# A change to a kernel

A Trainium2 kernel in Tile. Each change is traced through the code before it is run; then its result is given, and at the end why.

## The inputs

From the reference program:

~~~python
kernel_name = 'mk_adaln_ffn_d2_seqx_r4_fc2c5a'
~~~

The reference program's inputs, by name, type and shape:

~~~text
x: float32 [128, 64, 256]
cond_1024: float32 [128, 256]
L0_cond_W: float32 [256, 512]
L0_cond_b: float32 [256]
L0_cond_alpha: float32 [256]
L0_ffn_clip_x: float32 [1]
L0_ffn_clip_down: float32 [1]
L0_ffn_w_gate: float32 [704, 256]
L0_ffn_w_up: float32 [704, 256]
L0_ffn_w_down: float32 [256, 704]
L1_cond_w_q: float32 [256, 256]
L1_cond_b_q: float32 [256]
L1_cond_w_k: float32 [256, 256]
L1_cond_b_k: float32 [256]
L1_cond_w_v: float32 [256, 256]
L1_cond_b_v: float32 [256]
L1_cond_w_o: float32 [256, 256]
L1_cond_b_o: float32 [256]
L1_cond_w_f1: float32 [256, 1024]
L1_cond_b_f1: float32 [1024]
L1_cond_w_f2: float32 [1024, 256]
L1_cond_b_f2: float32 [256]
L1_cond_w_ada: float32 [256, 1536]
L1_cond_b_ada: float32 [1536]
L1_ffn_weight: float32 [256, 256]
L1_ffn_bias: float32 [256]
~~~

## The kernel

This version passes the check below. Parts that the changes do not touch are left out, as marked.

~~~python
import math
from contextlib import ExitStack, nullcontext
import numpy as np
import concourse.bass as bass
import concourse.tile as tile
from concourse import mybir
from concourse.masks import make_identity
from concourse._compat import with_exitstack
F32 = mybir.dt.float32
F32R = mybir.dt.float32r
BF16 = mybir.dt.bfloat16
I8 = mybir.dt.int8
F8 = mybir.dt.float8e4
AF = mybir.ActivationFunctionType
ALU = mybir.AluOpType
AX = mybir.AxisListType
PSUM = bass.MemoryType.PSUM
DRAM = bass.MemoryType.DRAM
P = 128
B, T, D = 128, 64, 256
NT = B * T
NTILE = NT // P
IF = 704
FF = 1024
H, HD = 16, 16
HV = HD + 1
QMAX = 127.0
EPS = 1e-7
EPS2 = EPS * EPS
TINY = 1e-15
ARTANH = (1.0 / 7.0, 1.0 / 5.0, 1.0 / 3.0)
TANH = (-17.0 / 315.0, 2.0 / 15.0, -1.0 / 3.0)
MAX_T = float(np.float32(1.0 - 1e-5))
R = 0.5 * math.log((1.0 + MAX_T) / (1.0 - MAX_T))
MAGIC = 12582912.0
GN = 4 * P
NG = NT // GN
AR = 8
TS = 4
CFG = {'rnd': 'S', 'ef': 8, 'fill': {'x1a': 'V', 'mod0': 'V'}, 'hold': [3, 0], 'mk': 2, 'raw': 1, 'mv': 6, 'xs': 3, 'la': 3, 'sb': 7, 'qks': 'GGGG', 'deq': 'VV', 'first': 1000, 'hb': 2, 'q_h': 'P', 'q_x1': 'P', 'q_xr': 'P', 'q_ot': 'P', 'q_out': 'P', 'q_ada': 'P', 'room': [[0.3, 0.3, 0.55], [0.5, 0.4, 0.2]], 'qv': 64, 'p1': 'GVGVGVGV', 'x1': 3, 'u1': 16, 'u2': 6, 'qkv': 2, 'sq': 1, 'uT1': 2, 'uT2': 2, 'qM': 2, 'kT': 2, 'e': 4, 'oT': 1, 'yT': 1, 'hq': 2, 'hl': 2, 'xr': 1, 'ot': 2, 'ada00': 2, 'ada02': 2, 'ada10': 2, 'ada12': 4, 'dn': 1, 'qk': 2, 'sc': 2, 'ao': 1, 'ml': 1, 'fp': 1, 'mod0': 'GGGV', 'mod1': 'VVVV', 'sqm0': 'SSSS', 'sqm1': 'SSSS', 'su0': 'VVVV', 'su1': 'VGVG', 'q8': 'GGGGGG', 'hqc': 'SSSVVV', 'qm': 'SSSS', 'x1a': 'GV', 'gate0': 'GGGG', 'gate1': 'GGGG', 'yb': 'GG', 'va': 'GGGG', 'sqt': 'SSSS', 'sqg': 'SSSS', 'sqo': 'SSVS', 'f2e': 'SSSS', 'early': 0, 'q8f': 'VVVVVV', 'hqf': 'SSSVVV', 'fl': 1, 'un': 2, 'jsu': 1, 'LA': 5, 'LM': 3, 'tl': 6, 'ord': 1, 'xt': 3, 'q_xt': 'P'}
GT = 4
NGR = NTILE // GT
TURN = 1800
RANK = {"front.q8": 910, "front.cast": 539, "front.mm": -718, "front.x1": -1305, "front.add": 174, "store.x1": 0, "a.turn": -1220, "a.hi": -1577, "a.lo": 495, "a.qkv": 46, "a.qkvcopy": -917, "a.sq": 2253, "a.nh": -44, "chain.h": -8170, "a.qk": -90, "a.va": -90, "a.turnq": -90, "a.qm": -1178, "a.kt": -1474, "a.sc": -90, "a.e": -877, "a.av": -90, "a.raw": -1338, "a.o": 3284, "a.turno": 1011, "a.ot": -3468, "a.wo": 975, "a.proj": -2819, "m.turn": 987, "m.hi": -123, "m.lo": -2161, "m.mm": 1726, "m.dot": -468, "m.copy": 301, "m.a": -355, "f.max": -10889, "f.q": 4682, "f.rnd": -1889, "f.deq": 4033, "f.turn": 167, "f.yt": 4664, "f.mm": 507, "load.ot": 10015, "f.add": -588, "store.out": -58, "x2n": 2724, "own": 641, "load.xt": -636, "chain.su": 4117, "chain.full": -5861, "chain.cf": -1389, "chain.ln": -2069, "chain.tail": -2513, "stats1": 1067, "stats2": 339, "load.mod0": -1252, "load.mod1": -208, "mod0.0": -3294, "mod0.1": -93, "mod0.2": 398, "mod0.3": -712, "mod1.0": 1137, "mod1.1": 2275, "mod1.2": -5509, "mod1.3": 1054, "sqm0": 2326, "sqm1": -1277, "clip0": -1974, "clip1": -1974, "sqt0": 462, "sqt1": -162, "gate0": -1900, "gate1": 755, "sqg0": -808, "sqg1": 4262, "xdot.a": -1630, "xdot.m": 1293, "load.h": -5461, "load.x": 0, "a.sqo": 76, "load.gate0": 3865, "load.gate1": 3539, "comb.a": 708, "comb.m": -2849}
LA, LM = CFG["LA"], CFG["LM"]
def _beta(a, b):
    return math.exp(math.lgamma(a) + math.lgamma(b) - math.lgamma(a + b))
RATIO = _beta(HD / 2, 0.5) / _beta(D / 2, 0.5)
def bc_in(ap, n):
    return ap.unsqueeze(2).broadcast_to((ap.shape[0], ap.shape[1], n))
def bc_out(ap, n):
    return ap.unsqueeze(1).broadcast_to((ap.shape[0], n, ap.shape[1]))
@with_exitstack
def tile_kernel(ctx, tc, a, out):
    nc = tc.nc
    V, S, G_, PE = nc.vector, nc.scalar, nc.gpsimd, nc.tensor
    dma = nc.sync.dma_start
    x_tok = a["x"].rearrange("b t d -> (b t) d").rearrange("(n p) d -> p n d", p=P)
    out_tok = out.rearrange("b t d -> (b t) d").rearrange("(n p) d -> p n d", p=P)
    const = ctx.enter_context(tc.tile_pool(name="const", bufs=1))
    dram = ctx.enter_context(tc.tile_pool(name="dram", bufs=1, space=DRAM))
    ada_d = dram.tile([B, AR, 6 * D], F32, name="ada_d")
    h_d = dram.tile([NG, 5, P, GN], F32, name="h_d")
    hr_d = dram.tile([NG // 2, P, GN], F32, name="hr_d")
    x1_d = dram.tile([P, NTILE, D], F32, name="x1_d")
    ident = const.tile([P, P], F32, name="ident")
    make_identity(nc, ident)
    def turn(dst, src):
        PE.transpose(dst, src, ident[: src.shape[0], : src.shape[0]])
    ones = const.tile([P, P], F32, name="ones")
    V.memset(ones, 1.0)
    ones3 = const.tile([P, 3, P], BF16, name="ones3")
    V.memset(ones3, 0.0)
    for n in range(3):
        V.memset(ones3[32 * n : 32 * n + 3, n, :], 1.0)
    mhead = const.tile([P, 4], F32, name="mhead")
    V.tensor_reduce(mhead, ident.rearrange("p (j v d) -> p v j d", v=4, d=HD), AX.XY, ALU.add)
    wt = ctx.enter_context(tc.tile_pool(name="wt", bufs=1))
    wqkv = wt.tile([P, 2, 2, 3 * D], F32R, name="wqkv")
    wm = wt.tile([P, 2, 2, 2 * D], F32R, name="wm")
    wo = wt.tile([P, 2, D], F32, name="wo")
    wfT = wt.tile([P, 2, D], F32, name="wfT")
    wdT = wt.tile([P, 6, D], BF16, name="wdT")
    bo = wt.tile([P, D], F32, name="bo")
    bf2 = wt.tile([P, D], F32, name="bf2")
    bb2 = wt.tile([P, 1], F32, name="bb2")
    rows3 = wt.tile([P, 2 * D], BF16, name="rows3")
    V.memset(rows3, 0.0)
    sdh = wt.tile([P, D], F32, name="sdh")
    cu = wt.tile([P, 1], F32, name="cu")
    ep = ctx.enter_context(tc.tile_pool(name="ep", bufs=1))
    def split(dst, src):
        hi, lo = dst
        S.copy(hi, src)
        G_.tensor_tensor(lo, src, hi.bitcast(F32), ALU.subtract)
    def pmax(pool, ps, dst, src):
        pt = ps.tile([P, 512], F32, name="pt", tag="pt")
        turn(pt[:1, :P], src)
        m = pool.tile([1, 1], F32, name="pmx", tag="pmx", bufs=2)
        V.tensor_reduce(m, pt[:1, :P], AX.X, ALU.max)
        pt = ps.tile([P, 512], F32, name="pt", tag="pt")
        PE.matmul(pt[:, :1], lhsT=ones[:1, :], rhs=m, start=True, stop=True)
        V.tensor_copy(dst, pt[:, :1])
    with ExitStack() as l0:
        fpool = l0.enter_context(tc.tile_pool(name="ffn0", bufs=1, side="right"))
        wgT = fpool.tile([P, 2, IF], BF16, name="wgT")
        wuT = fpool.tile([P, 2, IF], BF16, name="wuT")
        s_g = fpool.tile([P, 6], F32, name="s_g")
        s_u = fpool.tile([P, 6], F32, name="s_u")
        sd_bc = fpool.tile([P, D], F32, name="sd_bc")
        sx = fpool.tile([P, 1], F32, name="sx")
        sig = fpool.tile([P, 2], F32, name="sig")
        sgx = fpool.tile([P, 6], F32, name="sgx")
        sux = fpool.tile([P, 6], F32, name="sux")
        am = fpool.tile([P, 6, NG], F32, name="am")
        am1 = fpool.tile([P, 2], F32, name="am1")
        hs_ = l0.enter_context(ExitStack())
        hpool = hs_.enter_context(tc.tile_pool(name="hs", bufs=1, side="right"))
        with ExitStack() as sc_:
            hsT = hpool.tile([P, 2, T, B], F32, name="hsT")
            hmax = hpool.tile([P, T], F32, name="hmax")
            setup = sc_.enter_context(tc.tile_pool(name="setup", bufs=1))
            wk = sc_.enter_context(tc.tile_pool(name="scan", bufs=3))
            ps_t = sc_.enter_context(tc.tile_pool(name="ps_t", bufs=3, space=PSUM))
            ps_z = sc_.enter_context(tc.tile_pool(name="ps_z", bufs=2, space=PSUM))
            WT = setup.tile([P, 4, D], F32, name="WT")
            dma(out=WT, in_=a["c_WT"].rearrange("(k p) n -> p k n", p=P))
            h0T = setup.tile([P, 2, B], F32, name="h0T")
            dma(out=h0T, in_=a["condT"].rearrange("(c p) b -> p c b", p=P))
            alpha = setup.tile([P, 2], F32, name="alpha")
            dma(out=alpha, in_=a["c_alphaT"])
            leak = setup.tile([P, 2], F32, name="leak")
# ... lines 133 to 135 left out
            def load_x(n):
                t = wk.tile([P, 2, TS * B], F32, name="xt", tag="xt", bufs=3)
                dma(out=t, in_=xT[:, :, n * TS * B : (n + 1) * TS * B])
                xts.append(t)
            load_x(0)
            def split3(src, n_, e):
                out = []
                for i in range(3):
                    part = setup.tile([n_, src.shape[1]], BF16, name=f"s3p{i}", tag=f"s3p{n_}{src.shape[1]}{i}")
                    e.tensor_copy(part, src)
                    if i < 2:
                        e.tensor_tensor(src, src, part, ALU.subtract)
                    out.append(part)
                return out
            gate3 = setup.tile([P, D], BF16, name="gate3")
            V.memset(gate3, 0.0)
            ones4 = setup.tile([P, TS * B], BF16, name="ones4")
            V.memset(ones4, 1.0)
            def to_rows3(parts, dst):
                for i, part in enumerate(parts):
                    for n in range(part.shape[0]):
                        r = n // 2 * 32 + i
                        dma(out=dst[r : r + 1, n % 2 * D : (n % 2 + 1) * D], in_=part[n : n + 1, :])
            cb = setup.tile([1, D], F32, name="cb")
            dma(out=cb, in_=a["c_b"].partition_broadcast(1))
            to_rows3(split3(cb, 1, V), gate3)
            load_x(1)
            def mx_scale(sc, rc, src):
                V.tensor_reduce(sc, src.rearrange("p (n k) -> p n k", k=32), AX.X, ALU.max,
                                apply_absolute_value=True)
                V.tensor_scalar(sc, sc, 1.0 / 7.5, 1e-30, ALU.mult, ALU.max)
                V.reciprocal(rc, sc)
            def mx_round(q8, t):
                V.tensor_scalar(q8, t, 2.0 ** -6, 2.0 ** -27, ALU.mult, ALU.subtract, saturate=False)
            def bank():
                return ps_t.tile([P, 512], F32, name="pt", tag="pt")
            def stage(shape, src):
                t = setup.tile(shape, F32, name="st", tag="stage", bufs=3)
                dma(out=t, in_=src)
                return t
            def stage2(shape, src):
                t = setup.tile(shape, F32, name="st2", tag="stage2", bufs=2)
                dma(out=t, in_=src)
                return t
            def quant_rows(w, scale):
                V.tensor_reduce(scale, w, AX.X, ALU.max, apply_absolute_value=True)
                V.tensor_scalar(scale, scale, 1.0 / QMAX, None, ALU.mult)
                inv = setup.tile([P, 1], F32, name="winv", tag="winv", bufs=4)
                V.reciprocal(inv, scale)
                G_.tensor_scalar(w, w, inv, MAGIC, ALU.mult, ALU.add)
                G_.tensor_scalar(w, w, -MAGIC, 1.0, ALU.add, ALU.mult)
            def pieces():
                clips = setup.tile([P, 2], F32, name="clips")
# ... lines 189 to 192 left out
                for w, sc, dst in ((a["w_gate"], s_g, wgT), (a["w_up"], s_u, wuT)):
                    wn = setup.tile([P, 6, D], F32, name="wn", tag="stage", bufs=3)
# ... lines 195 to 197 left out
                    for j in range(6):
                        quant_rows(wn[:, j, :], sc[:, j : j + 1])
                        yield 0.5, 0, 0
                    for j in range(6):
                        pt = bank()
                        for c in range(2):
                            turn(pt[:, c * P : (c + 1) * P], wn[:, j, c * P : (c + 1) * P])
                        k = P if j < 5 else 64
                        S.copy(dst[:, :, j * P : j * P + k], pt[:, :D].rearrange("p (c n) -> p c n", c=2)[:, :, :k])
                        yield 0, 0.3, 0.25
                wnd = stage([P, 2, IF], a["w_down"].rearrange("(c p) k -> p c k", p=P))
                sd = setup.tile([P, 2], F32, name="sd")
# ... lines 210 to 212 left out
                for j in range(6):
                    pt = bank()
                    k = P if j < 5 else 64
                    for c in range(2):
                        turn(pt[:k, c * P : (c + 1) * P], wnd[:, c, j * P : j * P + k])
# ... lines 218 to 225 left out
                for c in range(2):
                    diag = setup.tile([P, P], F32, name="diag", tag="diag", bufs=2)
                    G_.tensor_scalar(diag, ident, sd[:, c : c + 1], 0.0, ALU.mult, ALU.add)
                    PE.matmul(pt[:, c * P : (c + 1) * P], lhsT=ones, rhs=diag, start=True, stop=True)
                S.copy(sd_bc, pt[:, :D])
# ... lines 231 to 234 left out
                r4 = setup.tile([4, D], F32, name="r4")
                for j, key in enumerate(("b_q", "b_k", "b_v", "f_b")):
                    dma(out=r4[j : j + 1, :], in_=a[key].partition_broadcast(1))
                to_rows3(split3(r4, 4, G_), rows3)
                for n, key in enumerate(("w_q", "w_k", "w_v")):
                    st = stage([P, 2, D], a[key].rearrange("(c p) k -> p c k", p=P))
                    sl = slice(n * D, (n + 1) * D)
                    for c in range(2):
                        split((wqkv[:, 0, c, sl], wqkv[:, 1, c, sl]), st[:, c, :])
                        yield 0, 0.35, 0
                st = stage([P, 2, D], a["f_w"].rearrange("(c p) k -> p c k", p=P))
                wsc = setup.tile([P, 2, 16], F32, name="wsc")
# ... lines 247 to 251 left out
                w8 = setup.tile([P, 2 * D], F8, name="w8")
# ... lines 253 to 263 left out
            def products():
                for w in range(2):
                    st = stage2([P, 2, 3 * D], a["w_ada"].rearrange("(c p) k -> p c k", p=P)[:, :, w * 3 * D : (w + 1) * 3 * D])
                    ba = setup.tile([P, 3 * D], F32, name="ba", tag="ba", bufs=2)
# ... lines 268 to 281 left out
                b1T = setup.tile([P, 8], F32, name="b1T")
# ... lines 283 to 285 left out
                r2 = setup.tile([1, 2 * D], F32, name="r2")
                for w, s_ in ((0, s1), (1, s2)):
# ... lines 288 to 293 left out
                    gst = setup.tile([P, 2, D], F32, name="gst", tag="gst", bufs=2)
# ... lines 295 to 310 left out
                bsq = setup.tile([P, 8], F32, name="bsq")
                bs1 = setup.tile([P, 1], F32, name="bs1")
# ... lines 313 to 318 left out
            for i in range(4):
                va = ep.tile([P, H, 2, HV], F32, name=f"va{i}", tag=f"va{i}", bufs=1)
                G_.memset(va, 0.0)
                for s in range(2):
                    G_.memset(va[s * T : (s + 1) * T, :, s, HD:HV], 1.0)
                vas.append(va)
            todo, left = [products(), pieces()], [[0.0] * 3] * 2
            pgs = {}
            def z_first(i):
                st = slice(i * B, (i + 1) * B)
                for c in range(2):
                    for k in range(2):
                        PE.matmul(pgs[0][c][:, st], lhsT=WT[:, 2 + k, c * P : (c + 1) * P], rhs=xts[0][:, k, st],
                                  start=(i == 0 and k == 0), stop=False, skip_group_check=True)
            def z_parts(n):
                pgs[n] = [ps_z.tile([P, TS * B], F32, name=f"pg{c}", tag=f"pg{c}") for c in range(2)]
                for c in range(2):
                    sl = slice(c * P, (c + 1) * P)
                    PE.matmul(pgs[n][c], lhsT=gate3[:, sl], rhs=ones4, start=True, stop=False)
                    for k in range(2):
                        PE.matmul(pgs[n][c], lhsT=WT[:, 2 + k, sl], rhs=xts[n][:, k, :],
                                  start=False, stop=(k == 1))
                        yield
            pgs[0] = [ps_z.tile([P, TS * B], F32, name=f"pg{c}", tag=f"pg{c}") for c in range(2)]
            z_first(0)
            for n in range(T // TS):
# ... lines 345 to 347 left out
                pg = pgs[n]
                ahead = z_parts(n + 1) if n + 1 < T // TS else iter(())
                for i in range(TS):
                    t = n * TS + i
                    st = slice(i * B, (i + 1) * B)
                    z = xt[:, :, st]
                    hp = h0T if t == 0 else hsT[:, :, t - 1, :]
                    for k in range(2):
                        for c in range(2):
# ... lines 357 to 362 left out
                    for c in range(2):
                        gate = wk.tile([P, B], F32, name="gate", tag=f"gate{c}", bufs=2)
                        S.activation(gate, pg[c][:, st], AF.Sigmoid)
                        with tc.issue_after(lv.ins) if c else nullcontext():
                            V.tensor_tensor(gate, gate, z[:, c, :], ALU.mult)
                        lv = V.scalar_tensor_tensor(gate, hp[:, c, :], leak[:, c : c + 1], gate, ALU.mult, ALU.add)
                        ls = S.activation(hsT[:, c, t, :], gate, AF.Tanh)
                    V.tensor_reduce(hmax[:, t : t + 1], hsT[:, :, t, :], AX.XY, ALU.max,
                                    apply_absolute_value=True)
                    with tc.issue_after(lv.ins), tc.issue_after(ls.ins), tc.issue_after(lp.ins):
                        if n == 0 and i + 1 < TS:
                            z_first(i + 1)
# ... lines 375 to 390 left out
            hm = setup.tile([P, 2], F32, name="hm")
            V.tensor_reduce(hm[:, 0:1], hmax, AX.X, ALU.max)
            pmax(setup, ps_t, hm[:, 1:2], hm[:, 0:1])
            V.tensor_scalar(sx, hm[:, 1:2], sig[:, 0:1], 1.0 / QMAX, ALU.mult, ALU.mult)
            isx = hpool.tile([P, 1], F32, name="isx")
# ... lines 396 to 398 left out
        xpool = l0.enter_context(tc.tile_pool(name="xq", bufs=1))
        xqT = xpool.tile([P, 2, NT], BF16, name="xqT")
        fw = l0.enter_context(tc.tile_pool(name="fw", bufs=3))
        xp = hs_.enter_context(tc.tile_pool(name="xp", bufs=3))
        NBB = 8
        for b0 in range(0, B, NBB):
            for c in range(2):
                q8 = xp.tile([P, NBB, T], I8, name="q8", tag="q8")
                src = hsT[:, c, :, b0 : b0 + NBB].rearrange("p t b -> p b t")
                if b0 < CFG["qv"]:
                    V.tensor_scalar(q8, src, isx, None, ALU.mult)
                else:
                    G_.tensor_scalar(q8, src, isx, 0.0, ALU.mult, ALU.add)
                q8f = q8.rearrange("p b t -> p (b t)")
                dst = xqT[:, c, b0 * T : (b0 + NBB) * T]
                if c == 0:
                    V.tensor_copy(dst, q8f)
                else:
                    S.copy(dst, q8f)
        hs_.close()
        ps_a = l0.enter_context(tc.tile_pool(name="ps_a", bufs=3, space=PSUM))
        ps_t = l0.enter_context(tc.tile_pool(name="ps_t2", bufs=1, space=PSUM))
        cnt, silu = [0], []
        def h_chunk(pg, pu, j, at, dst):
            sil = fw.tile([P, GN], F32, name="sil", tag="sil")
            silu.append(S.activation(sil, pg, AF.Silu, scale=sgx[:, j : j + 1]))
            hv = fw.tile([P, GN], F32, name="hv", tag="hv", bufs=6)
            cnt[0] += 1
            if CFG["p1"][cnt[0] % 8] == "G":
                uv = fw.tile([P, GN], F32, name="uv", tag="uv")
                S.activation(uv, pu, AF.Copy, scale=sux[:, j : j + 1])
                G_.tensor_tensor(hv, uv, sil, ALU.mult)
            else:
                V.scalar_tensor_tensor(hv, pu, sux[:, j : j + 1], sil, ALU.mult, ALU.mult)
            V.tensor_reduce(am[:, j, at : at + 1], hv, AX.X, ALU.max, apply_absolute_value=True)
            dma(out=dst, in_=hv)
        V.memset(am, 0.0)
        for tb in range(NG):
            sl = slice(tb * GN, (tb + 1) * GN)
            for j in range(5):
                pg = ps_a.tile([P, GN], F32, name="pgate", tag="pgate")
                pu = ps_a.tile([P, GN], F32, name="pup", tag="pup")
# ... lines 441 to 445 left out
            if tb % 2:
                pg = ps_a.tile([P, GN], F32, name="pgate", tag="pgate")
                pu = ps_a.tile([P, GN], F32, name="pup", tag="pup")
                for ps, w in ((pg, wgT), (pu, wuT)):
                    for c in range(2):
                        for q in range(2):
                            s2 = slice((tb - 1 + q) * GN, (tb + q) * GN)
                            PE.matmul(ps[q * 64 : (q + 1) * 64], lhsT=w[:, c, 640:IF], rhs=xqT[:, c, s2],
                                      start=(c == 0), stop=(c == 1))
                h_chunk(pg, pu, 5, tb, hr_d[tb // 2])
        V.tensor_reduce(am1[:, 0:1], am, AX.XY, ALU.max)
        pmax(fpool, ps_t, am1[:, 1:2], am1[:, 0:1])
        sh = fpool.tile([P, 1], F32, name="sh")
# ... lines 459 to 462 left out
def fused(ctx, tc, a, out_tok, x_tok, L):
    nc = tc.nc
    V, S, G_, PE = nc.vector, nc.scalar, nc.gpsimd, nc.tensor
    dma = nc.sync.dma_start
    with tc.issue_after(L["silu"][-1].ins):
        S.preload_act_table_set("natural_log_exp_and_others")
    wqkv, wm, wo, wfT, wdT = (L[k] for k in ("wqkv", "wm", "wo", "wfT", "wdT"))
    bo, bf2, bb2, rows3, sdh, cu = (L[k] for k in ("bo", "bf2", "bb2", "rows3", "sdh", "cu"))
    ones, ones3, mhead, turn = (L[k] for k in ("ones", "ones3", "mhead", "turn"))
    ada_d, h_d, hr_d, x1_d = (L[k] for k in ("ada_d", "h_d", "hr_d", "x1_d"))
    mx_scale, mx_round, ep, vas = (L[k] for k in ("mx_scale", "mx_round", "ep", "vas"))
    pl = ctx.enter_context(tc.tile_pool(name="fp", bufs=2))
    ps = ctx.enter_context(tc.tile_pool(name="fps", bufs=1, space=PSUM))
    one = ones[:, 0:1]
    len_pow = 4 * GT
    nhalf = ep.tile([P, len_pow], F32, name="nhalf", tag="nhalf", bufs=1)
    G_.memset(nhalf, -0.5)
    PASSES = ((0, 0), (1, 0), (0, 1))
    ENG = {"V": V, "G": G_, "S": S}
    Q = {"P": nc.sync, "S": S, "G": G_}
    def move(key, out, in_):
        Q[CFG["q_" + key]].dma_start(out=out, in_=in_)
    at = [0]
    turn_ = [-LA]
    base = tc.cur_priority + 4000
    def step(name):
        tc.cur_priority = base + (turn_[0] + LA) * TURN + RANK[name]
    def mk(name, n=2 * GT, bufs=CFG["mk"]):
        return pl.tile([P, n], F32, name=name, tag=name, bufs=bufs)
    class Pairs:
        def __init__(self, tag):
            self.t = [big(tag, [P, 2, D]) for _ in range(GT // 2)]
        def __getitem__(self, g):
            return self.t[g // 2][:, g % 2, :]
    def pick(key, g):
        es = CFG[key]
        if at[0] < CFG["ef"]:
            es = CFG["fill"].get(key, es)
        return es[g % len(es)]
    def bank(tag):
        return ps.tile([P, 512], F32, name=tag, tag=tag, bufs=CFG[tag])
    def big(tag, shape, dt=F32):
        return pl.tile(shape, dt, name=tag, tag=tag, bufs=CFG[tag])
    def square_sum(e, tag, src, acc):
        junk = pl.tile([P, D], BF16, name="junk", tag=f"junk{tag}{e}", bufs=1)
        if e == "S":
            S.activation(junk, src, AF.Square, accum_out=acc)
        else:
            V.scalar_tensor_tensor(junk, src, 1.0, src, ALU.mult, ALU.mult, accum_out=acc)
    def scale(e, dst, src, by):
        if e == "S":
            S.activation(dst, src, AF.Copy, scale=by)
        elif e == "V":
            V.tensor_scalar(dst, src, by, None, ALU.mult)
        else:
            G_.tensor_scalar(dst, src, by, 0.0, ALU.mult, ALU.add)
    def series(p, z, cs):
        V.scalar_tensor_tensor(p, z, cs[1] / cs[0], z, ALU.add, ALU.mult)
        V.scalar_tensor_tensor(p, p, cs[2] / cs[0], z, ALU.add, ALU.mult)
    def rsqrt(dst, src, tag):
        if src.shape[1] <= len_pow:
            G_.tensor_tensor(dst, src, nhalf[:, : src.shape[1]], ALU.pow)
            return
        t = pl.tile(list(src.shape), F32, name="rs", tag=f"rs{tag}", bufs=1)
        S.activation(dst, src, AF.Ln)
        S.activation(dst, dst, AF.Exp, scale=-0.5)
        V.tensor_tensor(t, dst, dst, ALU.mult)
        V.scalar_tensor_tensor(t, t, -0.5, src, ALU.mult, ALU.mult)
        V.scalar_tensor_tensor(dst, t, 1.5, dst, ALU.add, ALU.mult)
    def radial(src, tag, scale=R, top=1.0, plus=None):
        step(f"chain.{tag}")
        q, t = mk(f"{tag}q", src.shape[1]), mk(f"{tag}r", src.shape[1])
        G_.tensor_scalar(q, src, 0.0 if plus is None else plus, EPS2, ALU.add, ALU.max)
        rsqrt(t, q, tag)
        G_.tensor_scalar(t, t, scale, top, ALU.mult, ALU.min)
        return t
    def ln_coeffs(mv, xs=None):
        step("chain.ln")
        k = lambda name, bufs=1: mk(f"{name}ln", bufs=bufs)
        m, v = mv[:, :, 0], mv[:, :, 1]
        x2s, aa = k("x2s", CFG["xs"]), k("lna", CFG["la"])
        t, rn, n_, l1, l2, z, p, far, near, l1q = (
            k(i) for i in ("t", "rn", "n", "l1", "l2", "z", "p", "far", "near", "l1q"))
        S.activation(t, m, AF.Square)
# ... lines 547 to 557 left out
        rsqrt(rn, x2s, "n")
        V.tensor_tensor(n_, x2s, rn, ALU.mult)
        V.tensor_scalar(n_, n_, MAX_T, None, ALU.min)
        S.activation(l1, n_, AF.Ln, bias=one, scale=1.0)
        S.activation(l2, n_, AF.Ln, bias=one, scale=-1.0)
        V.tensor_tensor(rn, rn, far, ALU.mult)
        S.activation(near, far, AF.Copy, scale=-2.0 * ARTANH[0], bias=ARTANH[0])
        V.scalar_tensor_tensor(p, p, 1.0 / ARTANH[0], near, ALU.add, ALU.mult)
        V.tensor_tensor(l1, l1, l2, ALU.subtract)
        V.tensor_tensor(l1, l1, rn, ALU.mult)
        V.tensor_tensor(l1, l1, p, ALU.add)
        S.activation(l1q, l1, AF.Square)
        V.reciprocal(t, l1q)
        V.scalar_tensor_tensor(t, t, 1e-6, v, ALU.mult, ALU.add)
        rsqrt(aa, t, "v")
        if xs is not None:
            V.tensor_tensor(aa, aa, xs, ALU.mult)
        return x2s, aa
    def stats(mv, xs, tag):
        step(f"stats{tag}")
        bn = pl.tile([P, 6], F32, name="bn", tag=f"bn{tag}", bufs=2)
        V.bn_stats(bn, xs)
        V.bn_aggr(mv, bn)
    def load_ada(which, kind, n_, i):
        t = big(f"ada{which}{kind}", [P, n_, D])
        o = (3 * which + kind) * D
        rows = ada_d[2 * i : 2 * i + 2, :, o : o + n_ * D].rearrange("s r d -> (s r) d")
        move("ada", out=t, in_=rows.unsqueeze(1).broadcast_to((2 * AR, T // AR, n_ * D)))
        return t
    def modulate(src, nm, aa, which, i0, u, un):
        for g in range(GT):
            step(f"load.mod{which}")
            ss = load_ada(which, 0, 2, i0 + g)
            step(f"mod{which}.{g}")
            ug = u[g]
            if pick(f"mod{which}", g) == "G":
                G_.tensor_scalar(ug, src[g], nm[:, g : g + 1], aa[:, g : g + 1], ALU.add, ALU.mult)
                G_.tensor_tensor(ug, ug, ss[:, 1, :], ALU.mult)
                G_.tensor_tensor(ug, ug, ss[:, 0, :], ALU.add)
            else:
                V.scalar_tensor_tensor(ug, src[g], nm[:, g : g + 1], ss[:, 1, :], ALU.add, ALU.mult)
                V.scalar_tensor_tensor(ug, ug, aa[:, g : g + 1], ss[:, 0, :], ALU.mult, ALU.add)
            step(f"sqm{which}")
            square_sum(pick(f"sqm{which}", g), f"u{which}", ug, un[:, g : g + 1])
    def clip_ball(u, su, which):
        for g in range(GT):
            step(f"clip{which}")
            scale(pick(f"su{which}", g), u[g], u[g], su[:, g : g + 1])
    def tail_sums(av, gb, sums, g, which, tag):
        aa2, ga2, _ = sums
        step(f"sqt{which}")
        square_sum(pick("sqt", g), f"t{tag}", av, aa2[:, g : g + 1])
        step(f"gate{which}")
        ENG[pick(f"gate{which}", g)].tensor_tensor(av, av, gb, ALU.mult)
        step(f"sqg{which}")
        square_sum(pick("sqg", g), f"t{tag}", av, ga2[:, g : g + 1])
    def x_dot(xs, av, sums, g, tag):
        step(f"xdot.{tag}")
        junk = pl.tile([P, D], BF16, name="junk", tag=f"junkx{tag}", bufs=1)
        V.tensor_tensor_reduce(out=junk, in0=xs, in1=av, scale=1.0, scalar=0.0,
                               op0=ALU.mult, op1=ALU.add, accum_out=sums[2][:, g : g + 1])
    def tail_coeffs(ag2, xg, x2s, xs, own, src, cols):
# ... lines 620 to 624 left out
        rsqrt(r2, q2, "t")
        sa, n_, e, p, z, far = (k(i) for i in ("sa", "nn", "ee", "pp", "zz", "tf"))
        yc, y2, t1, xy, den, r, t1s = (k(i) for i in ("yc", "y2", "t1", "xy", "den", "rr", "t1s"))
        s_ = mk("scl", bufs=CFG["sb"])
        V.tensor_scalar(sa, r2[:, :gt], R, 1.0, ALU.mult, ALU.min)
        V.tensor_tensor(n_, q2[:, gt:], r2[:, gt:], ALU.mult)
        V.tensor_tensor(n_, n_, sa, ALU.mult)
        S.activation(e, n_, AF.Exp, scale=-2.0)
        S.activation(e, e, AF.Copy, scale=0.5, bias=0.5)
        S.activation(z, n_, AF.Square)
        V.tensor_scalar(far, z, 0.046875, None, ALU.is_ge)
        V.tensor_scalar(z, z, 0.046875, None, ALU.min)
        series(p, z, TANH)
        V.scalar_tensor_tensor(n_, far, 1.0, n_, ALU.subtract, ALU.mult)
        V.scalar_tensor_tensor(p, p, 1.0 / TANH[0], n_, ALU.add, ALU.mult)
        V.reciprocal(e, e)
        V.scalar_tensor_tensor(e, e, 1.0, far, ALU.subtract, ALU.mult)
# ... lines 642 to 649 left out
        V.tensor_scalar(den, den, EPS, None, ALU.max)
        V.reciprocal(den, den)
        V.scalar_tensor_tensor(t1, t1, 1.0, y2, ALU.add, ALU.add)
        S.activation(t1s, t1, AF.Copy, bias=TINY)
        if xs is not None:
            V.tensor_tensor(t1s, t1s, xs, ALU.mult)
        V.tensor_tensor(s_, t1s, den, ALU.mult)
        if own is not None:
            S.copy(own[:, cols], s_[:, src])
        V.reciprocal(t1, t1s)
        S.activation(r, x2s, AF.Copy, scale=-1.0, bias=1.0)
        V.tensor_tensor(yc, yc, t1, ALU.mult)
        V.tensor_tensor(r, r, yc, ALU.mult)
        return s_, r
    def combine(dst, w, av, r, g):
        V.scalar_tensor_tensor(dst, av, r[:, g : g + 1], w, ALU.mult, ALU.add)
    def two(p):
        return p.rearrange("p (i d) -> p i d", i=2)
    hls = []
    def load_h(pr):
        if pr >= NTILE // 2:
            return
        hl = ep.tile([P, 6, 2 * P], F32, name="hl", tag="hl", bufs=CFG["hl"])
        r = slice(pr // 2 % 2 * 64, pr // 2 % 2 * 64 + 64)
        ts = slice(pr % 2 * 2 * P, (pr % 2 + 1) * 2 * P)
        step("load.h")
        move("h", out=hl[:, 0:5, :], in_=h_d[pr // 2, :, :, ts].rearrange("j p t -> p j t"))
        move("h", out=hl[r, 5, :], in_=hr_d[pr // 4, r, ts])
        hls.append(hl)
    def runs(key, half):
        es, j = CFG[key], 0
        while j < 5:
            k = j + 1
            while k < 5 and es[k] == es[j]:
                k += 1
            yield es[j], slice(0, P), slice(j, k)
            j = k
        yield es[5], half, slice(5, 6)
    pairs = range(GT // 2)
    HA, HM = slice(0, GT), slice(GT, 2 * GT)
    mvs, x1s, us, uas, ums, tails = {}, {}, {}, {}, {}, {}
    def get_mv(k):
        if k not in mvs:
            step("own")
            mvs[k] = mk("mv", 4 * GT, CFG["mv"]).rearrange("p (g k) -> p g k", k=2)
            if k < 0 or k + LA >= NGR:
                G_.memset(mvs[k], 1.0)
        return mvs[k]
    def get_tail(k):
        if k not in tails:
            step("own")
            t = tails[k] = mk("ag2", 4 * GT, CFG["tl"]), mk("xg", bufs=CFG["tl"]), mk("x2n", bufs=CFG["tl"])
            if not LM <= k < NGR:
                for v in t:
                    G_.memset(v, 1.0)
        return tails[k]
    def sums(k, h):
        ag2, xg, _ = get_tail(k)
        return ag2[:, h], ag2[:, 2 * GT + h.start : 2 * GT + h.stop], xg[:, h]
    def front(i):
        i0 = at[0] = i * GT
        x1 = x1s[i] = Pairs("x1")
        mv1 = get_mv(i - LA)[:, HA, :]
        for h2 in pairs:
            pr = i0 // 2 + h2
            early = pr < CFG["early"]
            grp = pr // 2
            hs_ = slice((grp % 2) * 64, (grp % 2) * 64 + 64)
            hl = hls.pop(0)
            hq = big("hq", [P, 6, 2 * P], BF16)
            q8 = big("hb", [P, 6, 2 * P], I8)
            step("front.q8")
            for e, r, j in runs("q8f" if early else "q8", hs_):
                scale(e, q8[r, j, :], hl[r, j, :], cu[r])
            step("front.cast")
            for e, r, j in runs("hqf" if early else "hqc", hs_):
                if e == "V":
                    V.tensor_copy(hq[r, j, :], q8[r, j, :])
                else:
                    S.copy(hq[r, j, :], q8[r, j, :])
            load_h(pr + CFG["hl"])
            step("load.x")
            xr = big("xr", [P, 2, D])
            move("xr", out=xr, in_=x_tok[:, i0 + 2 * h2 : i0 + 2 * h2 + 2, :])
            step("front.mm")
            py = bank("dn")
            for i, j in [(i, j) for i in range(2) for j in range(5)] + [(0, 5), (1, 5)]:
                r = slice(0, P) if j < 5 else hs_
                PE.matmul(py[:, i * D : (i + 1) * D], lhsT=hq[r, j, i * P : (i + 1) * P], rhs=wdT[r, j, :],
                          start=(i == 0 and j == 0), stop=(j == 5), skip_group_check=True)
# ... lines 740 to 745 left out
            step("store.x1")
            move("x1", out=x1_d[:, i0 + 2 * h2 : i0 + 2 * h2 + 2, :], in_=x1.t[h2])
    def attention(i, u, sums):
        i0 = at[0] = i * GT
        oall = u
        tn = mk("tn", GT)
        for h2 in pairs:
            qkv = big("qkv", [P, 2, 3 * D])
            nh = mk("nh", 102, 2)
            uT = big("uT1", [P, 2, 2, 2 * P], F32R)
            step("a.turn")
            pt = bank("qk")
# ... lines 758 to 766 left out
            for xy in range(2):
                cs = slice(xy * P, (xy + 1) * P)
                for lo, hi in ((0, 512), (512, 768)):
                    step("a.qkv")
                    pm = bank("qk")
                    n_ = hi - lo
                    PE.matmul(pm[:, :n_], lhsT=ones3[:, lo // 512, :], rhs=rows3[:, :n_], start=True, stop=False)
                    for k in range(2):
                        for q, (w, z) in enumerate(PASSES):
                            PE.matmul(pm[:, :n_], lhsT=uT[:, z, k, cs], rhs=wqkv[:, w, k, lo:hi],
                                      start=False, stop=(k == 1 and q == 2))
                    step("a.qkvcopy")
                    S.copy(qkv[:, xy, lo:hi], pm[:, :n_])
                step("a.sq")
                sq = big("sq", [P, 3 * D])
                S.activation(sq, qkv[:, xy, :], AF.Square)
                step("a.nh")
                V.tensor_reduce(nh[:, xy * 48 : (xy + 1) * 48], sq.rearrange("p (h d) -> p h d", d=HD),
                                AX.X, ALU.add)
            step("chain.h")
            V.tensor_reduce(nh[:, 96:], nh[:, :96].rearrange("p (n h) -> p n h", h=H), AX.X, ALU.add)
            V.tensor_scalar(nh, nh, EPS2, None, ALU.max)
            rh = mk("rh", 102, 2)
# ... lines 790 to 796 left out
            kTs, qMs = [], []
            for xy in range(2):
                g = 2 * h2 + xy
                qk = qkv[:, xy, 0:512].rearrange("p (h d) -> p h d", d=HD)
                step("a.qk")
                ENG[pick("qks", g)].tensor_tensor(qk, qk, bc_in(comb[:, xy * 48 : xy * 48 + 32], HD), ALU.mult)
                step("a.va")
                va = vas[g % 4]
                for s in range(2):
                    r = slice(s * T, (s + 1) * T)
                    ENG[pick("va", g)].tensor_tensor(
                        va[r, :, s, 0:HD], qkv[r, xy, 512:768].rearrange("p (h d) -> p h d", d=HD),
                        bc_in(comb[r, xy * 48 + 32 : xy * 48 + 48], HD), ALU.mult)
                step("a.turnq")
                pt = bank("sc")
                for c in range(4):
                    turn(pt[:, c * P : (c + 1) * P], qkv[:, xy, c * P : (c + 1) * P])
                step("a.qm")
                qM = big("qM", [P, 2, 4, P])
                kT = big("kT", [P, 2, P])
                for v in range(4):
                    scale(CFG["qm"][v], qM[:, :, v, :], two(pt[:, 0:256]), mhead[:, v : v + 1])
                step("a.kt")
                S.copy(kT, two(pt[:, 256:512]))
                qMs.append(qM)
                kTs.append(kT)
            E = []
            for xy in range(2):
                step("a.sc")
                sc = [bank("sc") for _ in range(2)]
                for c in range(2):
                    for rr in range(2):
                        r = slice(rr * 64, (rr + 1) * 64)
                        for s in range(2):
                            PE.matmul(
                                sc[rr][s * T : (s + 1) * T, c * 256 : (c + 1) * 256].rearrange("p (v t) -> p v t", v=4),
                                lhsT=kTs[xy][r, c, s * T : (s + 1) * T],
                                rhs=qMs[xy][r, c, :, s * T : (s + 1) * T], start=True, stop=True,
                            )
                for rr in range(2):
                    step("a.e")
                    e = big("e", [P, 2, 4, T])
                    S.activation(e.rearrange("p c v t -> p (c v t)"), sc[rr], AF.Exp, scale=1.0 / math.sqrt(HD))
                    E.append(e)
            raw = big("raw", [P, H, 2, HV])
            for c in range(2):
                step("a.av")
                pav = bank("ao")
                pv = pav[:, : 8 * 2 * HV].rearrange("p (h s d) -> p h s d", h=8, s=2)
                for hh in range(8):
                    for xy in range(2):
                        PE.matmul(pv[xy * T : (xy + 1) * T, hh],
                                  lhsT=E[2 * xy + hh // 4][:, c, hh % 4, :], rhs=vas[(2 * h2 + xy) % 4][:, c * 8 + hh],
                                  start=True, stop=True)
# ... lines 851 to 853 left out
            rden = pl.tile([P, H, 2], F32, name="rden", tag="rden", bufs=2)
            V.reciprocal(rden, raw[:, :, :, HD])
            V.tensor_tensor(
                oall.t[h2].rearrange("p s (h d) -> p h s d", d=HD),
                raw[:, :, :, 0:HD], rden.unsqueeze(3).broadcast_to((P, H, 2, HD)), ALU.mult,
            )
            for g in (2 * h2, 2 * h2 + 1):
# ... lines 861 to 864 left out
        for h2 in pairs:
            step("a.turno")
            pt = bank("ao")
            for i in range(2):
                for c in range(2):
                    o = (2 * i + c) * P
                    turn(pt[:, o : o + P], oall[2 * h2 + i][:, c * P : (c + 1) * P])
            oT = big("oT", [P, 4, P])
            step("a.ot")
            S.copy(oT.rearrange("p c t -> p (c t)"), pt)
# ... lines 875 to 881 left out
            for i in range(2):
# ... lines 883 to 888 left out
                tail_sums(av[g], gb[:, 0, :], sums, g, 0, "a")
        return av
    def mlp(i, u, x2, sums):
        i0 = at[0] = i * GT
        fn2 = mk("fn2", GT)
        for h2 in pairs:
            uT = big("uT2", [P, 2, 2, 2 * P], F32R)
            step("m.turn")
            pt = bank("ml")
# ... lines 898 to 905 left out
            for i in range(2):
# ... lines 907 to 910 left out
                for k in range(2):
                    cs = slice(k * P, 2 * D)
                    for q, (w, z) in enumerate(PASSES):
                        PE.matmul(pm[:, cs], lhsT=uT[:, z, k, i * P : (i + 1) * P], rhs=wm[:, w, k, cs],
                                  start=False, stop=(k == 1 and q == 2))
                step("m.dot")
                junk3 = pl.tile([P, D], BF16, name="junk3", tag="junkz", bufs=1)
# ... lines 918 to 920 left out
                if pick("f2e", g) == "S":
                    S.copy(u[g], pm[:, D:])
                else:
                    V.tensor_copy(u[g], pm[:, D:])
        cf = radial(fn2, "cf", plus=bb2)
        av = u
        for g in range(GT):
# ... lines 928 to 933 left out
            x_dot(x2[g], av[g], sums, g, "m")
        return av
    def fp6(i, av, s2):
        i0 = at[0] = i * GT
        for h2 in pairs:
# ... lines 939 to 941 left out
            msc, mrc = mk("msc", 16), mk("mrc", 16)
            V.tensor_reduce(msc, yb, AX.X, ALU.max, apply_absolute_value=True)
            of = lambda v: v.rearrange("p (i n) -> p i n", i=2)
            hh = slice(2 * h2, 2 * h2 + 2)
            V.tensor_scalar(msc, msc, 1.0 / 7.5, 1e-30, ALU.mult, ALU.max)
            V.reciprocal(mrc, msc)
# ... lines 948 to 951 left out
            y8 = pl.tile([P, 2 * D], F8, name="y8", tag="y8", bufs=2)
            if pick("rnd", h2) == "S":
                S.activation(y8, y, AF.Copy, bias=-(2.0 ** -27), scale=2.0 ** -6, saturate=False)
            else:
                mx_round(y8, y)
            step("f.deq")
# ... lines 958 to 964 left out
            step("f.yt")
            yT = big("yT", [P, 4, P])
            S.copy(yT.rearrange("p c t -> p (c t)"), pt)
            step("f.mm")
# ... lines 969 to 974 left out
            step("load.ot")
            ot = big("ot", [P, 2, D])
            move("ot", out=ot, in_=x1_d[:, i0 + 2 * h2 : i0 + 2 * h2 + 2, :])
            step("f.add")
            V.tensor_tensor(ot, two(pm), ot, ALU.add)
            step("store.out")
            move("out", out=out_tok[:, i0 + 2 * h2 : i0 + 2 * h2 + 2, :], in_=ot)
    def norms(k, xs):
        on_a, on_m = k + LA < NGR, k >= 0
# ... lines 984 to 991 left out
        if on_m:
            um = ums[k] = Pairs("u2")
            todo.append((1, k, us[k], um, HM))
        if on_a:
            ua = uas[k + LA] = Pairs("u1")
            todo.append((0, k + LA, x1s[k + LA], ua, HA))
        for which, i, x, u, h in todo:
            at[0] = i * GT
# ... lines 1000 to 1041 left out
    for pr in range(CFG["hl"]):
# ... lines 1043 to 1062 left out
_INS = {
# ... lines 1064 to 1070 left out
_OUTS = [((B, T, D), "float32")]
def layouts(inputs):
    g = {k: np.ascontiguousarray(inputs[v]) for k, v in _INS.items()}
    tr = lambda v, *axes: np.ascontiguousarray(np.transpose(np.asarray(v), axes))
    g["xT"] = tr(inputs["x"], 2, 1, 0)
    g["condT"] = tr(inputs["cond_1024"], 1, 0)
    g["c_WT"] = tr(inputs["L0_cond_W"], 1, 0)
    g["c_alphaT"] = tr(np.reshape(inputs["L0_cond_alpha"], (2, P)), 1, 0)
    g["w_f1T"] = tr(inputs["L1_cond_w_f1"], 1, 0)
    g["b_f1T"] = tr(np.reshape(inputs["L1_cond_b_f1"], (8, P)), 1, 0)
    return g
def kernel(**inputs):
# ... lines 1083 to 1088 left out
    for name, arr in layouts(inputs).items():
        arrays[f"in_{name}_dram"] = arr
        aps[name] = nc.dram_tensor(
# ... lines 1092 to 1094 left out
    for i, (shape, dtype) in enumerate(_OUTS):
        dt = _mybir.dt.from_np(np.dtype(dtype))
        outs.append(nc.dram_tensor(f"out_{i}_dram", shape, dt, kind="ExternalOutput").ap())
# ... lines 1098 to 1102 left out
~~~

## The check

Each version is built for the chip and then run in the instruction-level simulator with its race detector on. The run must end, and the outputs must be finite and agree with the reference within bounds. A version can fail by a data race, a semaphore race, a deadlock, NaN or inf, wrong values, a read of memory that it has not written, or a refusal by the build. The simulator fills memory that was never written with NaN and refuses most reads of bytes that still belong to an earlier tile. Tile gives a tile its slot at its first write; tiles of one tag take their slots in the order in which the code first writes them, while other ready work may be reordered; a deadlock over slots is found when the kernel is built. The race detector takes semaphore waits and drains, with what follows from them, as order. Queue order serves between TensorE's matmuls and transposes, except in the row-tile case below; on another engine it does not order a compute instruction's write after an earlier compute instruction's read, whatever the distance. It also counts as data races, when nothing orders them, two engines on one PSUM bank and 32-partition quadrant, reads included; two matmuls from different row tiles of one tiling mode into one bank and quadrant; and two Pool instructions in which different Q7 cores both read or both write the same 16 partitions, the cores being counted from each operand's start partition. A wait on an engine's compute instruction covers its earlier compute instructions. Most reads of SBUF or PSUM bytes last written under another tensor's name are refused, padding included.

## Change 1, to the kernel above

~~~diff
--- before.py
+++ after.py
@@ -73,8 +73,8 @@
     V.memset(ones3, 0.0)
     for n in range(3):
         V.memset(ones3[32 * n : 32 * n + 3, n, :], 1.0)
-    mhead = const.tile([P, 4], F32, name="mhead")
-    V.tensor_reduce(mhead, ident.rearrange("p (j v d) -> p v j d", v=4, d=HD), AX.XY, ALU.add)
+    mhead = const.tile([P, 2], F32, name="mhead")
+    V.tensor_reduce(mhead, ident.rearrange("p (j v d) -> p v j d", v=2, d=HD), AX.XY, ALU.add)
     wt = ctx.enter_context(tc.tile_pool(name="wt", bufs=1))
     wqkv = wt.tile([P, 2, 2, 3 * D], F32R, name="wqkv")
     wm = wt.tile([P, 2, 2, 2 * D], F32R, name="wm")
@@ -812,9 +812,9 @@
                 for c in range(4):
                     turn(pt[:, c * P : (c + 1) * P], qkv[:, xy, c * P : (c + 1) * P])
                 step("a.qm")
-                qM = big("qM", [P, 2, 4, P])
+                qM = big("qM", [P, 2, 2, P])
                 kT = big("kT", [P, 2, P])
-                for v in range(4):
+                for v in range(2):
                     scale(CFG["qm"][v], qM[:, :, v, :], two(pt[:, 0:256]), mhead[:, v : v + 1])
                 step("a.kt")
                 S.copy(kT, two(pt[:, 256:512]))
@@ -825,11 +825,12 @@
                 step("a.sc")
                 sc = [bank("sc") for _ in range(2)]
                 for c in range(2):
-                    for rr in range(2):
-                        r = slice(rr * 64, (rr + 1) * 64)
+                    for j in range(4):
+                        r = slice(j * 32, (j + 1) * 32)
                         for s in range(2):
+                            o = c * 256 + j % 2 * P
                             PE.matmul(
-                                sc[rr][s * T : (s + 1) * T, c * 256 : (c + 1) * 256].rearrange("p (v t) -> p v t", v=4),
+                                sc[j // 2][s * T : (s + 1) * T, o : o + P].rearrange("p (v t) -> p v t", v=2),
                                 lhsT=kTs[xy][r, c, s * T : (s + 1) * T],
                                 rhs=qMs[xy][r, c, :, s * T : (s + 1) * T], start=True, stop=True,
                             )
~~~

### Trace

1. The diff, hunk by hunk.
 - Hunk 1: `mhead` goes from `[P, 4]` to `[P, 2]`, and the reduction of `ident` regroups its 128 columns with `v=2`, so j = 4 in place of 2. The buffer is in SBUF, pool `const`.
 - Hunk 2: `qM` goes from `[P, 2, 4, P]` to `[P, 2, 2, P]` (tag `qM`, 2 slots), and the masking loop runs twice in place of four times, on ScalarE.
 - Hunk 3: the score matmuls go from two 64-row groups `rr` to four 32-row groups `j`. The output is `sc[j // 2]`, columns `o : o + P`, with v=2. The two `sc` PSUM banks stay.

2. `mhead` values. In `ident.rearrange("p (j v d) -> p v j d", v=2, d=HD)`, column index = j*32 + v*16 + d. The reduction over j and d leaves `mhead[p, v]` = 1 where (p // 16) % 2 == v. Row 0 gives v=0, row 16 gives v=1, row 32 gives v=0, row 127 gives 127 // 16 = 7, so v=1. The output is [P, 2] and the reduction runs over two free axes, as VectorE can do. Both columns are written before use, by the `V.tensor_reduce` just below the allocation.

3. `qM` coverage. `for v in range(2)` writes `qM[:, :, 0, :]` and `qM[:, :, 1, :]`, which is the whole of `[P, 2, 2, P]`. `CFG["qm"][v]` is "S" for both, so `S.activation(dst, src, AF.Copy, scale=by)` takes `mhead[:, v : v + 1]`, a [P, 1] operand. The source is `two(pt[:, 0:256])`, shape [P, 2, P], as is the destination. No part of `qM` is read unwritten. The tile shrinks from 4 KiB to 2 KiB per partition, so space is no question.

4. Are the scores still the right ones? Before, head c*8 + rr*4 + v sat at `sc[rr]`, column c*256 + v*64 + t.
 - Now group j holds rows 32j to 32j+31, which are heads 2j and 2j+1 of chunk c. With v the head is c*8 + 2j + v. It lands in `sc[j // 2]` at c*256 + (j % 2)*128 + v*64 + t.
 - First trip, c=0, j=0: heads 0 and 1 at columns 0 and 64 of `sc[0]`. Middle, c=0, j=3: heads 6 and 7 in `sc[1]` at columns 128 and 192, i.e. rr=1, v=2 and 3 in the old numbering. Last, c=1, j=3: heads 14 and 15 in `sc[1]` at 384 and 448.
 - The reader `E[2 * xy + hh // 4][:, c, hh % 4, :]` expects head hh in bank hh // 4 at slot hh % 4. hh = 2j + v gives hh // 4 = j // 2 and hh % 4 = (j % 2)*2 + v. The mapping agrees, and the masked other head contributes zero to the 32-row contraction.

5. Are the new operands legal? `lhsT` is [32, 64], `rhs` is [32, 2, 64], and the output is [64, 2, 64] from a 128-column slice: 128 fp32 columns, inside one 2 KiB bank. The row starts are 0, 32, 64 and 96, which the Trainium skill page on TensorE gives as row tile positions. Output partitions start at 0 or 64. For both operands the partitions come from dim 0. No refusal shows here.

6. Is the bank fully written before `S.activation(e.rearrange(...), sc[rr], AF.Exp, ...)`? For `sc[0]`: c=0 with j=0 and 1 covers columns 0 to 255, c=1 covers 256 to 511, and s=0,1 covers partitions 0 to 127. It is complete. Does `start=True` harm neighbours? It clears bits, not data, over the bank and its written quadrants. Each element is written by exactly one matmul and nothing accumulates, so the data stands.

7. Which row tiles write which bank? This is the question hunk 3 opens. Before, rows 0–63 (rr=0) wrote only `sc[0]` and rows 64–127 (rr=1) only `sc[1]`: one row tile per bank.
 - Now, in order for c=0: j=0, s=0 reads rows 0–31 and writes `sc[0]` partitions 0–63, columns 0–127. j=0, s=1 writes partitions 64–127. j=1, s=0 reads rows 32–63 and writes `sc[0]` partitions 0–63, columns 128–255. j=1, s=1 does the same on partitions 64–127.
 - So `sc[0]` receives row tiles 0 and 32 in quadrants 0 and 1 (s=0) and again in quadrants 2 and 3 (s=1). `sc[1]` receives row tiles 64 and 96 likewise. All have K=32 and M=64, so they belong to one tiling mode.

8. Does anything order j=0, s=0 before j=1, s=0? Both are `PE.matmul` on one queue, with only the j=0, s=1 matmul between. The lines state no wait between them, and the two read disjoint rows of `kTs` and `qMs`. Disjoint columns do not help: the Trainium skill page on PSUM says two TensorE writes from different row tiles of one tiling mode into one bank and quadrant collide, and that software must synchronise them. Tile gives two TensorE instructions queue order only, which does not serve across row tiles. The check counts precisely this pair as a data race. It is followed to the failure.

9. Could completion in program order save the pair? The Trainium skill page on TensorE states that matmuls complete in order, but also that matmuls in different row groups run concurrently, starting about 4 ns apart. With 128 moving columns each, j=0 is still streaming when j=1 starts. The order of completion does not separate the accesses, so step 8 stands.

10. Remaining places. The first `Exp` on `sc[rr]` is a ScalarE read after TensorE writes, and Tile's tracking of the tile makes it wait. The slots of tags `sc`, `qM` and `e` are taken in the same order and number as before. Some lines of attention are left out, but the score loop is printed whole.

11. Forecast. Values, shapes, coverage and space all close. The one fault is two 32-row tiles sharing each `sc` bank and quadrant with no order between them. It occurs in the first score block of the first pair and on every schedule, since the program order of these matmuls leaves nothing between them that waits. The race detector is expected to report it as a PSUM bank conflict.

Verdict before the run: it fails with a data race (chance of passing: 4 in 100).

### Result

The version failed with a data race.

~~~text
PsumBankConflict: PSUM bank conflict (core 0): PE WRITE(sc_3263) and the earlier PE WRITE(sc_3263) both use PSUM bank 3, partitions 0-31, and nothing orders them: the earlier instruction is PE instruction #1577 and engine PE is only synchronized with PE instructions through #1559. PSUM collision: two Tensor Engine matmuls from different row tiles (stationary operands at SBUF partitions 0 and 32, tiling mode 32x64) write the same PSUM bank quadrant (partitions 0-63 and 0-63) without ordering. The PE array runs different row tiles of one tiling mode concurrently; on trn2 this is NRT error 1004 (PSUM_COLLISION) at 4 or more fp32 columns per matmul and silently wrong sums at 1-2 columns.
Prior Instruction I-3265 :  PE Matmult wait:S[Activation_49]>=501 out=[dt.float32@sc_3263_set:[[512, 64], [1, 128]]] in=[dt.float32@qM_3245_set:[[512, 32], [128, 2], [1, 64]], dt.float32@kT_3246_set:[[256, 32], [1, 64]]] start_tensor_calc=True stop_tensor_calc=True tile_size=(32, 64) tile_position=(0, 0) 
Current Instruction I-3267 :  PE Matmult out=[dt.float32@sc_3263_set+128:[[512, 64], [1, 128]]] in=[dt.float32@qM_3245_set+16384:[[512, 32], [128, 2], [1, 64]], dt.float32@kT_3246_set+8192:[[256, 32], [1, 64]]] start_tensor_calc=True stop_tensor_calc=True tile_size=(32, 64) tile_position=(32, 0) 
~~~

## Trying a fix

Steps 7 and 8 found this fault: the message's stationary operands at SBUF partitions 0 and 32 are j=0 and j=1, both writing `sc_3263`, bank 3. A repair must give each bank one row tile until `Exp` has read it; the `CFG` tags already fill eight banks.

~~~diff
--- before.py
+++ after.py
@@ -823,21 +823,21 @@
             E = []
             for xy in range(2):
-                step("a.sc")
-                sc = [bank("sc") for _ in range(2)]
-                for c in range(2):
-                    for j in range(4):
-                        r = slice(j * 32, (j + 1) * 32)
+                for j in range(4):
+                    r = slice(j * 32, (j + 1) * 32)
+                    step("a.sc")
+                    sc = bank("sc")
+                    for c in range(2):
                         for s in range(2):
-                            o = c * 256 + j % 2 * P
                             PE.matmul(
-                                sc[j // 2][s * T : (s + 1) * T, o : o + P].rearrange("p (v t) -> p v t", v=2),
+                                sc[s * T : (s + 1) * T, c * P : (c + 1) * P].rearrange("p (v t) -> p v t", v=2),
                                 lhsT=kTs[xy][r, c, s * T : (s + 1) * T],
                                 rhs=qMs[xy][r, c, :, s * T : (s + 1) * T], start=True, stop=True,
                             )
-                for rr in range(2):
                     step("a.e")
-                    e = big("e", [P, 2, 4, T])
-                    S.activation(e.rearrange("p c v t -> p (c v t)"), sc[rr], AF.Exp, scale=1.0 / math.sqrt(HD))
-                    E.append(e)
+                    if j % 2 == 0:
+                        e = big("e", [P, 2, 4, T])
+                        E.append(e)
+                    S.activation(e.rearrange("p c v t -> p c (v t)")[:, :, j % 2 * P : (j % 2 + 1) * P],
+                                 two(sc[:, 0:256]), AF.Exp, scale=1.0 / math.sqrt(HD))
             raw = big("raw", [P, H, 2, HV])
             for c in range(2):
~~~

Each `sc` tile now holds one row tile. With two slots, j=2 must wait for an `Exp` that itself waited for the earlier matmuls, so reuse is ordered. Columns 0 to 255 are all written and only they are read; two `Exp` calls fill each `e`. The count of score tiles per xy rises from two to four, which adds some risk of a slot deadlock, but each is released by its own reader. Chance of passing: 88 in 100.

The patched version passed the check.

The run confirms the new order, the two-part fill of each `e` and the 32-row scores; nothing was run on a chip. The patch cures the fault, at the price of four `Exp` calls per xy in place of two, half of each `sc` bank unused, and j=2 held until an earlier `Exp` ends. "A repair must give each bank one row tile until `Exp` has read it" is too strong: a wait between the row tiles' matmuls would also order them.

## Why change 1 failed

The PSUM page named in step 8 decides the case: different row tiles of one tiling mode may not write one bank and quadrant at the same time, and queue order does not order them. Row groups j=2 and j=3 shared `sc[1]` in the same way. Before the change, `r = slice(rr * 64, (rr + 1) * 64)` wrote `sc[rr]`, so each bank had one row tile. A chip would be harmed too: the page gives error 1004 at four or more fp32 columns per matmul, and these write 128.

The trace in hindsight. Step 7 decided it, by listing the row tiles that reach `sc[0]`, and step 8 by finding no wait between the two matmuls. The failing run stopped before step 4's head mapping was tested; the patched version keeps that mapping in `e`, and its outputs agreed with the reference. Step 6's coverage of a full bank belongs to the failing layout and was not run to its end; by recount it agrees with the code. Step 9's overlap in time is an inference from the TensorE page, which the simulator's report does not measure. Step 10's slot order touches attention, which is partly left out, but the verdict does not rest on it.

To carry over. When a change splits a contraction into smaller row groups, list for each PSUM bank and quadrant the row tiles that write it. Disjoint columns and TensorE queue order do not separate different row tiles of one tiling mode.
